# A change to a kernel

A Trainium2 kernel in raw Bass. Each change is traced through the code before it is run; then its result is given, and at the end why.

## The inputs

From the reference program:

~~~python
kernel_name = 'mk_seq_postln_d2_jaxref_r8_f2ff04'
~~~

The reference program's inputs, by name, type and shape:

~~~text
L0_attn_x: float32 [2, 1024, 128]
L0_attn_Wq: float32 [128, 128]
L0_attn_bq: float32 [128]
L0_attn_Wk: float32 [128, 128]
L0_attn_bk: float32 [128]
L0_attn_Wv: float32 [128, 1024]
L0_attn_bv: float32 [1024]
L0_attn_gamma: float32 [128]
L0_attn_beta: float32 [128]
L0_ffn_w1_w: float32 [512, 128]
L0_ffn_w1_s: float32 [512]
L0_ffn_w2_w: float32 [512, 128]
L0_ffn_w2_s: float32 [512]
L0_ffn_h1_w: float32 [512, 512]
L0_ffn_h1_s: float32 [512]
L0_ffn_h2_w: float32 [512, 512]
L0_ffn_h2_s: float32 [512]
L0_ffn_w3_w: float32 [128, 512]
L0_ffn_w3_s: float32 [128]
L1_attn_Wq: float32 [128, 128]
L1_attn_Wk: float32 [128, 128]
L1_attn_Wv: float32 [128, 128]
L1_attn_conv_q: float32 [128, 4]
L1_attn_conv_k: float32 [128, 4]
L1_attn_conv_v: float32 [128, 4]
L1_attn_Wb: float32 [128, 4]
L1_attn_fir_short: float32 [4, 32, 3]
L1_attn_fir_long: float32 [4, 32, 31]
L1_attn_Wg: float32 [128, 4]
L1_attn_bg: float32 [4]
L1_attn_Wl: float32 [128, 12]
L1_attn_bl: float32 [12]
L1_attn_log_temp: float32 [4]
L1_attn_rms_w: float32 [32]
L1_attn_Wo: float32 [128, 128]
L1_ffn_k0: bool [256, 512]
L1_ffn_k1: bool [512, 512]
L1_ffn_k2: bool [512, 128]
L1_ffn_s0: float32 []
L1_ffn_s1: float32 []
L1_ffn_s2: float32 []
~~~

## The kernel

This version passes the check below. Parts that the changes do not touch are left out, as marked.

~~~python
import concourse.bass as bass
from concourse import mybir
from contextlib import ExitStack
F32, F32R, BF16, U8 = mybir.dt.float32, mybir.dt.float32r, mybir.dt.bfloat16, mybir.dt.uint8
ALU = mybir.AluOpType
ACT = mybir.ActivationFunctionType
AX = mybir.AxisListType
P = 128
D = 128
B, S = 2, 1024
NT = B * S // P
GT = 512
GROUPS = B * S // GT
H0 = 8
NH = B * H0
# ... lines 16 to 20 left out
C = 32
CONV, FIRS, FIRL = 4, 3, 31
class Chain:
    def __init__(self, engine, semaphore, base=0):
        self.engine, self.semaphore, self.base, self.n = engine, semaphore, base, 0
# ... lines 26 to 35 left out
def build(nc, dr, out_dram):
    x_dram = dr["L0_attn_x"]
    q_scratch = nc.dram_tensor("q_scratch", (B, P, 3, S), F32, kind="Internal").ap()
    k_scratch = nc.dram_tensor("k_scratch", (B, P, 3, S), F32, kind="Internal").ap()
    with ExitStack() as ctx:
        program(nc, dr, out_dram, x_dram, q_scratch, k_scratch, ctx)
def program(nc, dr, out_dram, x_dram, q_scratch, k_scratch, ctx):
# ... lines 43 to 46 left out
    ps = ctx.enter_context(nc.psum_tensor("ps", [P, 8, 512], F32))
# ... lines 48 to 57 left out
    bc = prep[:].rearrange("p (b c n e) -> p b c n e", b=B, c=4, n=8)
# ... lines 59 to 61 left out
    head_ones, eye32 = sb("head_ones", [P, P]), sb("eye32", [P, C])
# ... lines 63 to 86 left out
    MAXB, RINGB, PVB = 0, 4, 7
# ... lines 88 to 95 left out
    qst, kst = sb("qst", [P, STACKS, S], F32R), sb("kst", [P, STACKS, S], F32R)
# ... lines 97 to 101 left out
    prob = sb("prob", [P, PROBS, S])
# ... lines 103 to 125 left out
    XCOLS = S + CONV - 1
# ... lines 127 to 138 left out
    inv_flat = sb4("inv_flat", [P, B, 3, C * C])
    tT0 = sb4("tT0", [P, 32, 2 * C])
    fir_diag = sb4("fir_diag", [P, TAPS, C])
    mt = tT0[:].rearrange("p a x -> p (a x)").rearrange("p (b c n e) -> p b c n e", b=B, c=4, n=8)
    state = sb4("state", [P, 33, B, C])
    filtered = sb4("filtered", [P, 2, 4, GT])
    ka = sb4("ka", [P, NT, 4, 2, C])
    vk = sb4("vk", [P, NT, 4, 2, C])
    low = sb4("low", [P, 4, NT, C])
    sb4("below_x4", [P, 2 * S])
    xf = sb4("xf", [P, GT])
    x_hi, x_lo = sb4("x_hi4", [P, B, XCOLS], F32R), sb4("x_lo4", [P, B, XCOLS], F32R)
    kq = sb4("kq", [P, 2, B * S])
    vpad = sb4("vpad", [P, B, S + FIRL - 1])
    ks, qs = kq[:, 0, :], kq[:, 1, :]
    rn = xn[:].rearrange("p a n d -> p a (n d)")
    lp, tp, prod = (inv_flat[:, :, i].rearrange("p b (i e) -> p b i e", i=C) for i in range(3))
    filtered_tok = filtered[:].rearrange("p k h (n g e) -> p k g n h e", n=4, g=4)
    blend = low[:].rearrange("p h (a n) e -> p (h a) (n e)", a=1)
    osq, oT = (vk[:, 8 * i:8 * i + 4].rearrange("p n h a e -> p (n h a e)").rearrange("p (i t) -> p i t", i=2) for i in range(2))
    mv3, st63, rs3 = mv, st6, rs
    u_blocks = low[:].rearrange("p h n e -> p (h n e)").rearrange("p (n h d e) -> p n h d e", n=8, h=4, d=2)
    low_dram = nc.dram_tensor("low_dram", (B, 4, 8, 4, C, C), F32, kind="Internal").ap()
    inv_dram = nc.dram_tensor("inv_dram", (B, 4, 8, 4, C, C), F32, kind="Internal").ap()
    def uw(b, r, n, h):
        o = (4 * n + h) * 64
        return inv_flat[r, b].rearrange("p i e -> p (i e)")[:, o:o + 64]
    def rows(ap, g):
        return ap[:, GT * g:GT * g + GT]
    def v_rows(g):
        return vpad[:, g // 2, FIRL - 1 + GT * (g % 2):FIRL - 1 + GT * (g % 2) + GT]
    def heads(ap):
        return ap.rearrange("p (n h e) -> p n h e", h=4, e=C)
    def per_head(ap):
        return ap.rearrange("p n (h o) -> p n h o", o=1).broadcast_to([P, ap.shape[1], 4, C])
    FINAL = (0, 2, 1, 3)
    sub.close()
    blocks = ExitStack()
    def sb_blocks(name, shape, dt=F32):
        return blocks.enter_context(nc.sbuf_tensor(name, shape, dt))
    sb_blocks("below_state", [P, LIVE + 6 * C * C + 2 * C * C + TAPS * C + C])
    tT1 = sb_blocks("tT1", [P, 32, 2 * C])
    sb_blocks("below_kd", [P, C + 4 * S + 4 * S + 4 * S + 2 * S + C])
    kd0 = sb_blocks("kd0", [P, 8, 4, 2, 2, C])
    kd1 = sb_blocks("kd1", [P, 8, 4, 2, 2, C])
    blocks.close()
    tT, kd = (tT0, tT1), (kd0, kd1)
    last_stage = ExitStack()
    def sb5(name, shape, dt=F32):
        return last_stage.enter_context(nc.sbuf_tensor(name, shape, dt))
    sb5("live", [P, LIVE])
    h_hi, h_lo = sb5("h_hi5", [P, 2, FB, GT], F32R), sb5("h_lo5", [P, 2, FB, GT], F32R)
    y_feat = sb5("y_feat5", [P, GT])
    mv4, st64, rs4 = sb5("mv4", [P, GROUPS, 4, 2]), sb5("st64", [P, GROUPS, 4, 6]), sb5("rs4", [P, GROUPS, 4])
    x_lo_flat, wc_flat = x_lo[:].rearrange("p b c -> p (b c)"), wc_parts[:].rearrange("p a i k c -> p (a i k c)")
# ... lines 194 to 200 stand in the diff
        def sem_first(name):
            first_sems.append(sem(name))
            return first_sems[-1]
        x_in = [sem_first(f"x_in{g}") for g in range(GROUPS)]
        ln_weights_in, qk_weights_in, wv_in = sem_first("ln_weights_in"), sem_first("qk_weights_in"), sem_first("wv_in")
        qk_bias_in = sem_first("qk_bias_in")
        bv_in, bv_summed, bv_psum, bv_spread = sem_first("bv_in"), sem_first("bv_summed"), sem_first("bv_psum"), sem_first("bv_spread")
        ident_ready, ones_set, ones_in = sem_first("ident_ready"), sem_first("ones_set"), sem_first("ones_in")
        x_stats_ready, x_rstd_ready, xn_ready = sem_first("stats_ready"), sem_first("rstd_ready"), sem_first("xn_ready")
        xnT_psum, xnT_ready, wv_summed = sem_first("xnT_psum"), sem_first("xnT_ready"), sem_first("wv_summed")
        q_psum, k_psum, v_psum = sem_first("q_psum"), sem_first("k_psum"), sem_first("v_psum")
        q_hi, k_hi, q_lo, k_lo, v_ready = sem_first("q_hi"), sem_first("k_hi"), sem_first("q_lo"), sem_first("k_lo"), sem_first("v_ready")
        first_rows_stored = sem_first("first_rows_stored")
        splits_stored = [sem_first(f"splits_stored{g}") for g in range(GROUPS)]
        stack_in = [sem_first(f"stack_in{p}") for p in range(STACKS)]
        max_psum, max_done = sem_first("max_psum"), sem_first("max_done")
        shift_split, shift_in = sem_first("shift_split"), [sem_first("shift_in0"), sem_first("shift_in1")]
        ring_psum, ring_done = sem_first("ring_psum"), sem_first("ring_done")
        pv_done, folded_ready, out_divided, out_added = sem_first("pv_done"), sem_first("folded_ready"), sem_first("out_divided"), sem_first("out_added")
        dve_step, pool_step = sem("dve_step"), sem("pool_step")
        masks_ready, cleared = sem("masks_ready"), sem("cleared")
        padded, temp_exp = sem("padded"), sem("temp_exp")
        T_BANK, V_BANK = (4, 5, 4, 4), 7
        Q_BANK, K_BANK = (0, 2, 5, 5), (1, 3, 6, 6)
        BV_BANK = 6
        EARLY = 2 * DK0
        def score_step(u, m):
            return 4 * (u + 1) + LAG + m
        def pv_step(u, m):
            return score_step(u, m) + PV_LAG + (u % 2 == 0 and m == 0)
        def shift_step(u):
            return 4 * (u + 1) + 2
        LAST = pv_step(UNITS - 1, 3)
        ring = {}
        for step in range(LAST + 1):
            for u in range(UNITS):
                if shift_step(u) == step:
                    ring["shift", u] = len(ring)
                for m in range(4):
                    if score_step(u, m) == step:
                        ring["score", u, 2 * m] = len(ring)
                        ring["score", u, 2 * m + 1] = len(ring)
        ring_order = sorted(ring, key=ring.get)
        def half_of(columns, half):
            return columns.rearrange("p (j a c) -> p a j c", a=2, c=P)[:, half]
        stats1_ready, rstd1_ready, x1_ready = sem("ln1_stats"), sem("ln1_rstd"), sem("x1_ready")
        stats2_ready, rstd2_ready, x2_ready = sem("ln2_stats"), sem("ln2_rstd"), sem("x2_ready")
        x1T_psum, x1T_hi, x1T_lo = sem("x1T_psum"), sem("x1T_hi"), sem("x1T_lo")
        gate_psum, up_psum = sem("gate_psum"), sem("up_psum")
        gate_silu, h_ready = sem("silu_done"), sem("h_ready")
        hid2_psum = sem("hid_psum")
        hi2_ready, lo2_ready = sem("h_hi_ready"), sem("h_lo_ready")
        y2_psum, y2_scaled, y2T_psum, y2_added = sem("y_psum"), sem("y_scaled"), sem("yT_psum"), sem("y_added")
        again = iter(first_sems)
# ... lines 255 to 271 left out
        tT_zeroed, state_zeroed, kd_zeroed, kd_in = sem4("tT_zeroed"), sem4("state_zeroed"), sem4("kd_zeroed", 2), sem4("kd_in", 2)
# ... lines 273 to 275 left out
        uw_psum, uw_ready, mg_psum, m_ready, g_ready, b_psum, b_ready = (
            sem4("uw_psum"), sem4("uw_ready"), sem4("mg_psum"), sem4("m_ready"), sem4("g_ready"), sem4("b_psum"), sem4("b_ready"))
# ... lines 278 to 293 left out
        def _(sp):
# ... lines 295 to 330 left out
            for r in (48, 112):
                sp.dma_start(kst[r:r + 2, :, :].bitcast(F32), ones_row.rearrange("p (o t) -> p o t", o=1).broadcast_to([2, STACKS, S])).then_inc(ones_in, 16)
# ... lines 333 to 339 left out
            def load_ffn_weights(i):
# ... lines 341 to 343 left out
                elif i < 11:
# ... lines 345 to 350 left out
            for h in range(NH):
# ... lines 352 to 366 left out
                if h == 7:
                    for i, n in enumerate(CONVS):
                        sp.dma_start(wqkv[:, i, :], dr[f"L1_attn_W{n}"]).then_inc(w4_in, 16)
                        sp.dma_start(tap_rows[:, i, :], dr[f"L1_attn_conv_{n}"].rearrange("(o c) k -> o (c k)", o=1).broadcast_to([P, P * CONV])).then_inc(w4_in, 16)
# ... lines 371 to 374 left out
                if h == 8:
# ... lines 376 to 378 left out
                    for dst, name, n in ((gate_bias[:, 0:4], "bg", 4), (gate_bias[:, 4:16], "bl", 12), (temp[:], "log_temp", 4)):
                        sp.dma_start(dst, dr["L1_attn_" + name].rearrange("(o n) -> o n", o=1).broadcast_to([P, n])).then_inc(w4_in, 16)
# ... lines 381 to 393 left out
            for i in range(3):
                sp.dma_start(s_in[:, i:i + 1], dr[f"L1_ffn_s{i}"].rearrange("(o n) -> o n", o=1).broadcast_to([P, 1])).then_inc(signs_in, 16)
            for b in range(B):
# ... lines 397 to 426 left out
        def place_u(engine_copy, eng, b, chunks):
            eng.wait_ge(uw_ready, 4 * b + 4)
# ... lines 429 to 436 left out
        def invert(engine, eng, link, b):
            eng.wait_ge(low_in[b], 16)
            for j in range(C - 1):
                n, m = j + 1, C - 1 - j
                part = prod[:, b, 0:n, 0:m]
                link(engine.tensor_tensor(part, lp[:, b, j + 1:C, j:j + 1].rearrange("p i o -> p o i").broadcast_to([P, n, m]),
                                          tp[:, b, 0:n, j:j + 1].broadcast_to([P, n, m]), ALU.mult))
# ... lines 444 to 451 left out
        def times_beta(engine, eng, g):
            for i, ready, done in ((0, vtok_ready, vb_ready), (1, ktok_ready, kb_ready)):
                eng.wait_ge(ready, g + 1)
                for n in range(4):
                    t = 4 * g + n
                    src = vtok[:, t, :].rearrange("p (h e) -> p h e", h=4) if i == 0 else ka[:, t, :, 0, :]
                    last = engine.tensor_tensor(vk[:, t, :, i, :], src,
                                                gates[:, t, 0:4].rearrange("p (h o) -> p h o", o=1).broadcast_to([P, 4, C]), ALU.mult)
                last.then_inc(done[g // 2], 1)
        def triangles_times_beta(engine, eng, g):
            eng.wait_ge(tri_masked, g + 1)
            t = 4 * g
            for h in range(4):
                tri = low[:, h, t:t + 4, :]
                last = engine.tensor_tensor(tri, tri, gates[:, t:t + 4, h:h + 1].broadcast_to([P, 4, C]), ALU.mult)
            last.then_inc(low_ready[g // 2], 1)
        @block.scalar
        def _(act):
# ... lines 470 to 587 left out
            for g in range(GROUPS):
                for i in range(3):
                    act.wait_ge(conv_psum, 3 * g + i + 1)
                    dst = (rows(ks, g), rows(qs, g), v_rows(g))[i]
# ... lines 592 to 606 left out
            def clear_keys(b):
                nc.scalar.copy(kd[b][:].rearrange("p n h a d e -> p (n h a d e)"), zero[:].broadcast_to([P, 32 * 4 * C])).then_inc(kd_zeroed[b], 1)
# ... lines 609 to 612 left out
            def copy_filtered(k):
                act.wait_ge(fir_psum, 2 - k)
                for h in range(4):
                    nc.scalar.copy(filtered[:, k, h, :], ps[:, FIR_BANK[k] + h, :]).then_inc(fir_copied, 1)
            def copy_filtered_tokens(k):
                for h in range(4):
                    act.wait_ge(fir_tok_psum, 4 * (1 - k) + h + 1)
                    nc.scalar.copy(filtered[:, k, h, :], ps[:, FIR_BANK[k] + h, :]).then_inc(fir_tok_ready, 1)
            def copy_uw(b):
                act.wait_ge(uw_psum, b + 1)
                for k in range(4):
                    nc.scalar.copy(inv_flat[:, b].rearrange("p i e -> p (i e)")[:, 512 * k:512 * k + 512],
                                   ps[:, UW_BANK[b] + k, :]).then_inc(uw_ready, 1)
            def copy_b(b):
                act.wait_ge(b_psum, b + 1)
                for c in range(4):
                    last = nc.scalar.copy(bc[:, b, c], ps[:, B_BANK[b] + c // 2, :].rearrange("p (n d e) -> p n d e", d=2, e=C)[:, :, c % 2, :])
# ... lines 630 to 710 left out
        def _(pool):
# ... lines 712 to 749 left out
            def finish_head(h):
                pool.wait_ge(folded_ready, 2 * h + 2)
                f = folded[:, h % 2]
                link(nc.gpsimd.tensor_tensor(att[:], f[:, :, 0:DK0], rsum[:].rearrange("p (m o) -> p m o", o=1).broadcast_to([P, 8, DK0]), ALU.mult))
# ... lines 754 to 777 left out
            def make_masks(h):
                q = slice(32 * h, 32 * h + 32)
                link(nc.gpsimd.memset(head_ones[q, q], 1.0))
                link(nc.gpsimd.tensor_copy(eye32[q, :], ident[q, q]))
# ... lines 782 to 804 left out
                    pool.wait_ge(out_added, u // 2 - 1)
                    link(make_masks(0))
            for g in range(3):
                rstd2(g, stats1_ready, rstd1_ready, mv, rs)
            finish_head(NH - 2)
            finish_head(NH - 1)
            pool.wait_ge(out_added, NH)
            for h in range(1, 3):
                link(make_masks(h))
            make_masks(3).then_inc(masks_ready, 1)
            pool.wait_ge(masks_ready, 1)
            rstd2(3, stats1_ready, rstd1_ready, mv, rs)
            rstd2(0, stats2_ready, rstd2_ready, mv2, rs2)
            pool.wait_ge(cleared, 1)
            link(nc.gpsimd.memset(xf[:, 0:2 * (CONV - 1)], 0.0))
            for b in range(B):
                link(nc.gpsimd.tensor_copy(x_hi[:, b, 0:CONV - 1], xf[:, 0:CONV - 1]))
                link(nc.gpsimd.tensor_copy(x_lo[:, b, 0:CONV - 1], xf[:, 0:CONV - 1]))
            nc.gpsimd.memset(vpad[:, :, 0:FIRL - 1], 0.0).then_inc(padded, 1)
            for g in range(1, GROUPS):
                rstd2(g, stats2_ready, rstd2_ready, mv2, rs2)
            pool.wait_ge(y2T_psum, GROUPS)
            link(nc.gpsimd.memset(zero[:], 0.0))
            link(nc.gpsimd.memset(tT0[:], 0.0))
            nc.gpsimd.memset(tT1[:], 0.0).then_inc(tT_zeroed, 1)
            start_inverse(nc.gpsimd, link, 0)
            pool.wait_ge(rest_in, 16 * 7)
            eye = eye32[:].rearrange("p (o e) -> p o e", o=1)
            nc.gpsimd.tensor_tensor(fir_diag[:, 0:FIRL, :], eye.broadcast_to([P, FIRL, C]),
                                    fir_l[:].rearrange("p (t o) -> p t o", o=1).broadcast_to([P, FIRL, C]), ALU.mult)
            nc.gpsimd.tensor_tensor(fir_diag[:, FIRL:TAPS, :], eye.broadcast_to([P, FIRS, C]),
                                    fir_s[:].rearrange("p (t o) -> p t o", o=1).broadcast_to([P, FIRS, C]), ALU.mult).then_inc(diag_ready, 1)
            nc.gpsimd.tensor_scalar(wo1[:], wo1[:], rmsw[:, 0:1], None, ALU.mult).then_inc(wo_scaled, 1)
            for g in range(2):
                pool.wait_ge(beta_ready, g + 1)
                times_beta(nc.gpsimd, pool, g)
                triangles_times_beta(nc.gpsimd, pool, g)
            pool.wait_ge(signs_in, 16 * 6)
            link(nc.gpsimd.tensor_scalar(s_sign[:, 0:2], s_in[:, 0:2], 0.0, 2.0, ALU.is_ge, ALU.mult))
            link(nc.gpsimd.tensor_scalar(s_sign[:, 0:2], s_sign[:, 0:2], -1.0, None, ALU.add))
            link(nc.gpsimd.tensor_tensor(s_out[:, 0:2], s_in[:, 0:2], s_sign[:, 0:2], ALU.mult))
            link(nc.gpsimd.tensor_scalar(s_out[:, 2:3], s_in[:, 2:3], 8.0, None, ALU.mult))
            link(nc.gpsimd.tensor_tensor(s_out[:, 2:3], s_out[:, 2:3], s_out[:, 0:1], ALU.mult))
            link(nc.gpsimd.tensor_tensor(s_out[:, 2:3], s_out[:, 2:3], s_out[:, 1:2], ALU.mult))
            link(nc.gpsimd.tensor_scalar(s_twice[:], s_sign[:, 1:2], 2.0, None, ALU.mult))
            link(nc.gpsimd.memset(s_neg[:], -1.0))
            nc.gpsimd.tensor_tensor(s_neg[:, 0:1], s_neg[:, 1:2], s_sign[:, 1:2], ALU.mult).then_inc(scalars_ready, 1)
            invert(nc.gpsimd, pool, link, 0)
            for b in range(B):
                pool.wait_ge(low_stored[b], 64)
            nc.gpsimd.memset(low[:], 0.0).then_inc(low_zeroed, 1)
            pool.wait_ge(mix_done, 1)
            pool.wait_ge(g_ready, 1)
            for g in FINAL:
                last = nc.gpsimd.tensor_tensor(vtok[:, 4 * g:4 * g + 4, :].rearrange("p n (h e) -> p n h e", h=4),
# ... lines 860 to 870 stand in the diff
                nc.gpsimd.tensor_tensor(v4, v4, filtered_tok[:, 1, g], ALU.add).then_inc(local_ready, 1)
            def rstd(i, stats, mvt, rst, ready):
                g = FINAL[i]
                pool.wait_ge(stats, i + 1)
                link(nc.gpsimd.tensor_scalar(rst[:, g, :], mvt[:, g, :, 1], LN_EPS, None, ALU.add))
                nc.gpsimd.tensor_tensor(rst[:, g, :], rst[:, g, :], neg_half[:, 0:4], ALU.pow).then_inc(ready, 1)
            for i in range(3):
                rstd(i, stats_ready, mv3, rs3, rstd_ready)
            rstd(3, stats_ready, mv3, rs3, rstd_ready)
            for i in range(GROUPS):
                rstd(i, stats5_ready, mv4, rs4, rstd5_ready)
        @block.vector
        def _(dve):
            link = Chain(dve, dve_step)
            def row_stats(g, ready, st, mvt):
                if ready is stats1_ready:
                    dve.wait_ge(out_added, 4 * g + 4)
                for n in range(4):
                    last = nc.vector.bn_stats(st[:, g, n, :], X[:, 4 * g + n, :])
                link(last)
                for n in range(4):
                    last = nc.vector.bn_aggr(mvt[:, g, n, :], st[:, g, n, :])
                last.then_inc(ready, 1)
            def normalise_rows2(g, rstd, ready, mvt, rst):
                dve.wait_ge(rstd, g + 1)
                for n in range(4):
                    tile = X[:, 4 * g + n, :]
                    last = nc.vector.tensor_scalar(tile, tile, mvt[:, g, n, 0:1], rst[:, g, n:n + 1], ALU.subtract, ALU.mult)
                last.then_inc(ready, 1)
            def split_x1(g):
                dve.wait_ge(x1T_hi, g + 1)
                nc.vector.tensor_tensor(x1t_lo[:], ps[:, 1, :], x1t_hi[:].bitcast(F32), ALU.subtract).then_inc(x1T_lo, 1)
            def gate_up(g, o):
                dve.wait_ge(gate_silu, 4 * g + o + 1)
                dve.wait_ge(up_psum, 4 * g + o + 1)
                nc.vector.scalar_tensor_tensor(hf[:, o, :], ps[:, 4 + o, :], ffn_scale[:, 1, o:o + 1], hf[:, o, :],
                                               ALU.mult, ALU.mult).then_inc(h_ready, 1)
            def rest(g, layer, o):
                dve.wait_ge(hi2_ready, 12 * g + 4 * layer + o + 1)
                nc.vector.tensor_tensor(h2_lo[:, layer, o, :], hf[:, o, :], h2_hi[:, layer, o, :].bitcast(F32), ALU.subtract).then_inc(lo2_ready, 1)
            def add_y(g):
                dve.wait_ge(y2T_psum, g + 1)
                x4 = X[:, 4 * g:4 * g + 4, :].rearrange("p n d -> p (n d)")
                nc.vector.tensor_tensor(x4, x4, ps[:, 7, :], ALU.add).then_inc(y2_added, 1)
            def split_x(g):
                dve.wait_ge(xhi_ready, g + 1)
                cols = slice(CONV - 1 + GT * (g % 2), CONV - 1 + GT * (g % 2) + GT)
                nc.vector.tensor_tensor(x_lo[:, g // 2, cols], ps[:, 0, :], x_hi[:, g // 2, cols].bitcast(F32), ALU.subtract).then_inc(xlo_ready, 1)
            def square(g, i):
                dve.wait_ge(silu_done, 3 * g + i + 1)
                if g >= 1:
                    dve.wait_ge(ss_psum, 2 * g - 1 + i)
                t = rows((ks, qs)[i], g)
                nc.vector.tensor_tensor(sq[:, i, :], t, t, ALU.mult).then_inc(sq_ready, 1)
            def normalise(g, i):
                dve.wait_ge(rn_ready, 2 * g + i + 1)
                t = rows((ks, qs)[i], g)
                nc.vector.tensor_tensor(t, t, rn[:, i, :], ALU.mult).then_inc(normed, 1)
            def gate_logits(g):
# ... lines 930 to 934 left out
                nc.vector.tensor_tensor(gates[:, n4, 4:8], gp[:, :, 4:8], bias[:, :, 0:4].broadcast_to([P, 4, 4]), ALU.add)
                link(nc.vector.tensor_tensor(mixw[:, n4, :], gp[:, :, 8:20], bias[:, :, 4:16].broadcast_to([P, 4, 12]), ALU.add))
                for j in range(3):
                    last = nc.vector.tensor_tensor(mixw[:, n4, j:12:3], mixw[:, n4, j:12:3],
                                                   temp[:].rearrange("p (o h) -> p o h", o=1).broadcast_to([P, 4, 4]), ALU.mult)
# ... lines 940 to 943 left out
                nc.vector.tensor_tensor(logits, logits, gm.rearrange("p (a o) -> p a o", o=1).broadcast_to([P, 16, 3]),
# ... lines 945 to 950 left out
            def masks(g):
                dve.wait_ge(tri_psum, g + 1)
                n4 = slice(4 * g, 4 * g + 4)
                def mask4(m):
                    return m[:].rearrange("p (a o e) -> p a o e", a=1, o=1).broadcast_to([P, 4, 4, C])
# ... lines 956 to 990 left out
            def values(g):
                b, half = g // 2, g % 2
                dve.wait_ge(v_psum, g + 1)
                nc.vector.tensor_tensor(vp[:, 8 * b:8 * b + 8, 4 * half:4 * half + 4, 0:DK0],
                                        ps[:, V_BANK, :].rearrange("p (t h e) -> p h t e", t=4, e=DK0),
                                        bv_all[:].rearrange("p (h o e) -> p h o e", o=1, e=DK0).broadcast_to([P, 8, 4, DK0]), ALU.add).then_inc(v_ready, 1)
# ... lines 997 to 1008 left out
            def row_max(u, j):
# ... lines 1010 to 1013 left out
                pair = ps[:, MAXB + 2 * (s % 2):MAXB + 2 * (s % 2) + 2, :].rearrange("p c t -> p (c t)")
                nc.vector.tensor_reduce(nmx[:, u % 2, j:j + 1], pair, AX.X, ALU.max, negate=True).then_inc(max_done, 1)
# ... lines 1016 to 1071 left out
                    rest(g, 1, o)
                if g >= 1:
                    normalise_rows2(g - 1, rstd2_ready, x2_ready, mv2, rs2)
                rest(g, 2, 0)
                if g + 1 < GROUPS:
                    split_x1(g + 1)
                else:
                    split_x(0)
                for o in range(1, FB):
                    rest(g, 2, o)
                if g + 1 < GROUPS:
                    gate_up(g + 1, 0)
                    gate_up(g + 1, 1)
            dve.wait_ge(temp_exp, 1)
            dve.wait_ge(w4_in, 16 * W4_LOADS)
            gate_logits(0)
            split_x(1)
            square(0, 0)
            add_y(GROUPS - 1)
            square(0, 1)
            dve.wait_ge(y2_added, GROUPS)
            row_stats(GROUPS - 1, stats2_ready, st62, mv2)
            gate_sigmoids(0)
            normalise(0, 0)
            normalise_rows2(GROUPS - 1, rstd2_ready, x2_ready, mv2, rs2)
            normalise(0, 1)
            start_inverse(nc.vector, link, 1)
            for g in range(1, GROUPS):
                gate_logits(g)
                if g + 1 < GROUPS:
                    split_x(g + 1)
                square(g, 0)
                square(g, 1)
                if g == 1:
                    dve.wait_ge(masks_ready, 1)
                masks(g - 1)
                if g >= 3:
                    triangles_times_beta(nc.vector, dve, g - 1)
                    times_beta(nc.vector, dve, g - 1)
                gate_sigmoids(g)
                normalise(g, 0)
                normalise(g, 1)
            masks(3)
            triangles_times_beta(nc.vector, dve, 3)
            times_beta(nc.vector, dve, 3)
            dve.wait_ge(gates_exp, GROUPS)
            logits = mixw[:].rearrange("p n (h j) -> p (n h) j", j=3)
            gs = gsum[:].rearrange("p n h -> p (n h)")
            nc.vector.tensor_scalar(keep_local[:], gates[:, :, 4:8], -1.0, 1.0, ALU.mult, ALU.add)
            link(nc.vector.tensor_reduce(gs, logits, AX.X, ALU.add))
            link(nc.vector.reciprocal(gs, gs))
            link(nc.vector.tensor_tensor(gs, gs, keep_local[:].rearrange("p n h -> p (n h)"), ALU.mult))
            nc.vector.tensor_tensor(logits, logits, gs.rearrange("p (a o) -> p a o", o=1).broadcast_to([P, 4 * NT, 3]),
                                    ALU.mult).then_inc(mix_done, 1)
            invert(nc.vector, dve, link, 1)
# ... lines 1127 to 1141 stand in the diff
                g = FINAL[i]
                n4 = slice(4 * g, 4 * g + 4)
                for k in range(2):
                    part = filtered_tok[:, k, g]
                    last = nc.vector.tensor_tensor(part, part, per_head(mixw[:, n4, 2 - k:12:3]), ALU.mult)
                last.then_inc(weighted, 1)
            place_u(nc.vector.tensor_copy, dve, 0, (2, 3))
            transitions(0)
            dve.wait_ge(fir_tok_ready, 8)
            weigh(0)
            weigh(1)
            weigh(2)
            weigh(3)
            dve.wait_ge(signs_in, 16 * 6)
            nc.vector.tensor_tensor(sw0[:], k0[:, 0, :], k0[:, 1, :], ALU.subtract)
            place_u(nc.vector.tensor_copy, dve, 1, (2, 3))
            transitions(1)
            def blend_global(i):
                g = FINAL[i]
                dve.wait_ge(o_psum, i // 2 + 1)
                for a in range(2):
                    src = ps[:, 4 + 2 * (i // 2):6 + 2 * (i // 2), 256 * a + P * (i % 2):256 * a + P * (i % 2) + P]
                    last = nc.vector.tensor_tensor(heads(blend[:, g, :])[:, :, 2 * a:2 * a + 2, :], src.rearrange("p k (n e) -> p n k e", e=C),
                                                   per_head(gates[:, 4 * g:4 * g + 4, 4:8])[:, :, 2 * a:2 * a + 2, :], ALU.mult)
                last.then_inc(gated, 1)
            def blend_local(i):
                g = FINAL[i]
                dve.wait_ge(gated, i + 1)
                dve.wait_ge(local_ready, i + 1)
                nc.vector.tensor_tensor(blend[:, g, :], blend[:, g, :], vtok[:, 4 * g:4 * g + 4, :].rearrange("p n d -> p (n d)"), ALU.add).then_inc(blended, 1)
            def sum_squares(i):
                g = FINAL[i]
                dve.wait_ge(osq_ready, i + 1)
                nc.vector.tensor_reduce(oss[:, g, :], osq[:, i % 2, :].rearrange("p (a e) -> p a e", e=C), AX.X, ALU.add).then_inc(oss_ready, 1)
            def scale_o(i):
                g = FINAL[i]
                dve.wait_ge(ors_ready, i + 1)
                b3 = blend[:, g, :].rearrange("p (a e) -> p a e", e=C)
                nc.vector.tensor_tensor(b3, b3, ors[:, g, :].rearrange("p (a o) -> p a o", o=1).broadcast_to([P, 16, C]), ALU.mult).then_inc(o_scaled, 1)
            def add_y4(i):
                g = FINAL[i]
                dve.wait_ge(y_psum, i + 1)
                x4 = X[:, 4 * g:4 * g + 4, :].rearrange("p n d -> p (n d)")
                nc.vector.tensor_tensor(x4, x4, ps[:, Y4_BANK, :], ALU.add).then_inc(y4_added, 1)
            def statistics(i, added, st, mvt, ready):
                g = FINAL[i]
                dve.wait_ge(added, i + 1)
                for n in range(4):
                    last = nc.vector.bn_stats(st[:, g, n, :], X[:, 4 * g + n, :])
                link(last)
                for n in range(4):
                    last = nc.vector.bn_aggr(mvt[:, g, n, :], st[:, g, n, :])
                last.then_inc(ready, 1)
            def normalise_rows(i, rstd, mvt, rst, ready):
                g = FINAL[i]
# ... lines 1197 to 1222 left out
            dve.wait_ge(b_ready, B)
            for j in range(STEPS):
                added = bc[:, :, j % 4, j // 4, :]
                if j == 0:
                    nc.vector.tensor_copy(state[:, 1], added).then_inc(state_ready, 1)
                else:
                    dve.wait_ge(state_psum, j)
                    nc.vector.tensor_tensor(state[:, j + 1], ps[:, j % 2, 0:B * C].rearrange("p (b e) -> p b e", b=B), added,
# ... lines 1231 to 1292 left out
        def _(pe):
# ... lines 1294 to 1466 left out
            def row_scores(u, j):
# ... lines 1468 to 1475 left out
                nc.tensor.matmul(ps[:, bank + 1, :], qst[64:112, p, P * k:P * k + P], kst[64:112, p, GT:S],
# ... lines 1477 to 1587 left out
                if g >= 1:
                    triangles(g - 1)
                conv(g, 2)
                if g >= 1:
                    k_to_tokens(g - 1)
                sums(g, 1)
            v_to_tokens(GROUPS - 1)
            triangles(GROUPS - 1)
            k_to_tokens(GROUPS - 1)
            def filter_values(k, taps):
                for t in taps:
                    for i in range(16):
                        h, g = i % 4, (i + i // 4) % 4
                        f = slice(32 * h, 32 * h + 32)
                        off = GT * (g % 2) + (0, FIRL - FIRS)[k] + t
                        last = nc.tensor.matmul(ps[32 * g:32 * g + 32, FIR_BANK[k] + h, :], fir_diag[f, (0, FIRL)[k] + t, :], vpad[f, g // 2, off:off + GT],
                                                start=(t == 0), stop=(t == (FIRL, FIRS)[k] - 1), skip_group_check=True)
                return last
            def filtered_to_tokens(k):
                for h in range(4):
                    pe.wait_ge(fir_copied, 4 * (1 - k) + h + 1)
                    for n in range(4):
                        last = nc.tensor.transpose(ps[:, FIR_BANK[k] + h, P * n:P * n + P], filtered[:, k, h, P * n:P * n + P], ident[:])
                    last.then_inc(fir_tok_psum, 1)
            pe.wait_ge(diag_ready, 1)
            pe.wait_ge(att_ready, GROUPS)
            filter_values(1, range(FIRS)).then_inc(fir_psum, 1)
            pe.wait_ge(ktok_ready, GROUPS)
            pe.wait_ge(ln_done, 2 * GROUPS)
            pe.wait_ge(gates_biased, GROUPS)
            filter_values(0, range(8))
            filtered_to_tokens(1)
            filter_values(0, range(8, FIRL)).then_inc(fir_psum, 1)
            def pair(p):
                return slice(64 * p, 64 * p + 64)
            def times_inverse(b):
                pe.wait_ge(inv_in[b], 4 * 16)
                pe.wait_ge(vb_ready[b], 2)
                pe.wait_ge(kb_ready[b], 2)
                for n in range(8):
                    for h in range(4):
                        for p in range(2):
                            r = pair(p)
                            last = nc.tensor.matmul(ps[r, UW_BANK[b] + n // 2, (4 * (n % 2) + h) * 64:(4 * (n % 2) + h) * 64 + 64], tT[b][r, 8 * h + n, :],
                                                    vk[r, 8 * b + n, h].rearrange("p a e -> p (a e)"), start=True, stop=True)
                last.then_inc(uw_psum, 1)
            def inputs_of_state(b):
                pe.wait_ge(u_placed, 2 * b + 2)
                for n in range(8):
                    for p in range(2):
                        r = pair(p)
                        for h in range(4):
                            last = nc.tensor.matmul(ps[32 * h:32 * h + 32, B_BANK[b] + p, 2 * C * n:2 * C * n + 2 * C],
                                                    ka[r, 8 * b + n, h, 0, :], u_blocks[r, n, h].rearrange("p d e -> p (d e)"), start=True, stop=True)
                last.then_inc(b_psum, 1)
# ... lines 1643 to 1653 stand in the diff
                o = 256 * (h // 2) + P * b + C * (n % 4)
                return 4 + 2 * (n // 4) + h % 2, slice(o, o + C)
            def begin_outputs(b, n, pairs_of_heads=(0, 1)):
                for h in range(2 * pairs_of_heads[0], 2 * pairs_of_heads[-1] + 2):
                    bank, cols = o_place(b, n, h)
                    for p in range(2):
                        r = pair(p)
                        last = nc.tensor.matmul(ps[r, bank, cols], kd[b][r, n, h, 1].rearrange("p d e -> p (d e)"), uw(b, r, n, h)[:, 0:32],
                                                start=(b == 0 and n % 4 == 0 and h < 2), stop=False, skip_group_check=True)
                return last
            pe.wait_ge(fir_tok_ready, 4)
            def keep_busy(bank, n):
                for _ in range(n):
                    nc.tensor.matmul(ps[:, bank, :], sw1[:, 0, 0:P], sw1[:, 1, :], start=True, stop=True)
            pe.wait_ge(signs_ready, 1)
            keep_busy(7, 4)
            filtered_to_tokens(0)
# ... lines 1671 to 1691 stand in the diff
                return ps[32 * c:32 * c + 32, bank, cols]
            def outputs(n, i):
                for b in range(B):
                    for h in range(4):
                        f, c = slice(32 * h, 32 * h + 32), (h + i) % 4
                        last = nc.tensor.matmul(o_region(b, n, c, h), qs[f, chunk(8 * b + n, c)], state[f, 4 * n + c, b, :], start=False,
                                                stop=True, skip_group_check=True)
                return last
            pe.wait_ge(g_ready, B)
            pe.wait_ge(m_ready, B)
            pe.wait_ge(b_ready, B)
            def o_to_features(i, tiles):
                g = FINAL[i]
                pe.wait_ge(o_scaled, i + 1)
                if i >= 1:
                    pe.wait_ge(oT_ready, i)
                for n in tiles:
                    last = nc.tensor.transpose(ps[:, OT_BANK, P * n:P * n + P], blend[:, g, P * n:P * n + P], ident[:])
                if tiles[-1] == 3:
                    last.then_inc(oT_psum, 1)
            def project(i, tiles):
                pe.wait_ge(oT_ready, i + 1)
                if i >= 1:
                    pe.wait_ge(y4_added, i)
                for n in tiles:
                    last = nc.tensor.matmul(ps[:, Y4_BANK, P * n:P * n + P], oT[:, i % 2, P * n:P * n + P], wo1[:], start=True, stop=True)
                if tiles[-1] == 3:
                    last.then_inc(y_psum, 1)
            pe.wait_ge(wo_scaled, 1)
            for j in range(1, STEPS):
                n, c = j // 4, j % 4
                pe.wait_ge(state_ready, j)
                for b in range(B):
                    for h in range(4):
                        f = slice(32 * h, 32 * h + 32)
                        last = nc.tensor.matmul(ps[f, j % 2, C * b:C * b + C], mt[f, b, c, n, :], state[f, j, b, :], start=True, stop=True)
                last.then_inc(state_psum, 1)
                if j == 4:
                    pe.wait_ge(o_begun, 1)
                if j == 20:
                    pe.wait_ge(o_begun, 2)
                if n >= 1:
                    last = outputs(n - 1, c)
                if 1 <= j < 4:
                    for t in ((0, 1), (2,), (3,))[j - 1]:
                        begun = begin_outputs(1, t)
                if 4 <= j < 20:
                    begun = begin_outputs(c // 2, 3 + n, (c % 2,))
                if j < 28:
                    keep_busy(3, 1)
                if j == 3 or j == 19:
                    begun.then_inc(o_begun, 1)
                if j == 19:
                    last.then_inc(o_psum, 1)
                if j == 30:
                    last.then_inc(o_piece, 1)
                if j == 26:
                    o_to_features(0, (0, 1))
                if j == 27:
                    o_to_features(0, (2, 3))
                if j == 28:
                    project(0, (0, 1))
                if j == 29:
                    project(0, (2, 3))
            pe.wait_ge(state_ready, STEPS)
            outputs(6, 3).then_inc(o_piece, 1)
            for i in range(4):
                pe.wait_ge(o_piece, i + 1)
                outputs(7, i).then_inc(o_psum if i == 3 else o_piece, 1)
            o_to_features(1, (0, 1, 2, 3))
            keep_busy(0, 3)
            def x3_transposes(i):
                g = FINAL[i]
                pe.wait_ge(x3_ready, i + 1)
                if i == 0:
                    pe.wait_ge(oT_ready, 2)
                for n in range(4):
                    last = nc.tensor.transpose(ps[:, X3T_BANK[i], P * n:P * n + P], X[:, 4 * g + n, :], ident[:])
                last.then_inc(x3T_psum, 1)
            def first(i):
                pe.wait_ge(x3T_hi, i + 1)
                pe.wait_ge(x3T_lo, i + 1)
                for o in range(FB):
                    if o == Y4_BANK and i < 3:
                        pe.wait_ge(y4_added, i + 2)
                    w = sw0[:, P * o:P * o + P]
                    nc.tensor.matmul(ps[:, o, :], w, xt_lo, start=True, stop=False)
                    nc.tensor.matmul(ps[:, o, :], w, xt_hi, start=False, stop=True).then_inc(hid_psum[0], 1)
            def hidden(i, o):
                if o == 2 and i == 0:
                    pe.wait_ge(gated, GROUPS)
                if o == 2 and i >= 1:
                    pe.wait_ge(y5_added, i)
                for k in range(FB):
                    if o == 0:
                        pe.wait_ge(lo_ready, 8 * i + k + 1)
                    w = sw1[:, k, P * o:P * o + P]
                    nc.tensor.matmul(ps[:, 4 + o, :], w, h_lo[:, 0, k, :], start=(k == 0), stop=False)
                    last = nc.tensor.matmul(ps[:, 4 + o, :], w, h_hi[:, 0, k, :], start=False, stop=(k == FB - 1))
                last.then_inc(hid_psum[1], 1)
            def y_to_tokens(i):
                pe.wait_ge(y5_scaled, i + 1)
                for n in range(4):
                    last = nc.tensor.transpose(ps[:, 6, P * n:P * n + P], y_feat[:, P * n:P * n + P], ident[:])
                last.then_inc(y5T_psum, 1)
            project(1, (0, 1, 2, 3))
            keep_busy(0, 4)
            x3_transposes(0)
            keep_busy(0, 6)
# ... lines 1801 to 1828 left out
def kernel(**inputs):
# ... lines 1830 to 1834 left out
    for name, a in inputs.items():
# ... lines 1836 to 1838 left out
        elif name.startswith("L0_ffn") and name.endswith("_w"):
            a = a.T
        elif name.startswith("L0_ffn") and name.endswith("_s") and a.size > 128:
            a = a.reshape(-1, 128).T
        elif a.ndim == 0:
# ... lines 1844 to 1847 left out
    out = nc.dram_tensor("out", (B * S, D), _mybir.dt.float32, kind="ExternalOutput").ap()
    build(nc, dr, out)
    r = _run(nc, [arrays], core_ids=[0])
    return r.results[0]["out"].reshape(B, S, D)
~~~

## The check

Each version is built for the chip and then run in the instruction-level simulator with its race detector on. The run must end, and the outputs must be finite and agree with the reference within bounds. A version can fail by a data race, a semaphore race, a deadlock, NaN or inf, wrong values, a read of memory that it has not written, or a refusal by the build. The simulator fills memory that was never written with NaN and refuses most reads of bytes that still belong to an earlier tile.

## Change 1, to the kernel above

~~~diff
--- before.py
+++ after.py
@@ -194,7 +194,7 @@
     sw1 = wc_flat[:, 0:FB * FH].rearrange("p (k n) -> p k n", k=FB)
     sw2 = wc_flat[:, FB * FH:FB * FH + FB * D].rearrange("p (k n) -> p k n", k=FB)
     xt_hi, xt_lo = x_lo_flat[:, GT:2 * GT], x_lo_flat[:, 2 * GT:3 * GT]
-    FIR_BANK, UW_BANK, MG_BANK, B_BANK = (0, 4), (4, 0), (0, 4), (4, 0)
+    FIR_BANK, UW_BANK, MG_BANK, B_BANK = (0, 4), (4, 0), (0, 0), (6, 6)
     OT_BANK, Y4_BANK, X3T_BANK = 2, 3, (2, 1, 1, 1)
     with nc.Block() as block:
         first_sems = []
@@ -860,11 +860,10 @@
                                                vtok[:, 4 * g:4 * g + 4, :].rearrange("p n (h e) -> p n h e", h=4),
                                                per_head(mixw[:, 4 * g:4 * g + 4, 0:12:3]), ALU.mult)
             link(last)
+            pool.wait_ge(uw_psum, B)
+            nc.gpsimd.memset(state[:, 0], 0.0).then_inc(state_zeroed, 1)
+            pool.wait_ge(g_ready, 2)
             for i, g in enumerate(FINAL):
-                if i == 2:
-                    pool.wait_ge(uw_psum, B)
-                    nc.gpsimd.memset(state[:, 0], 0.0).then_inc(state_zeroed, 1)
-                    pool.wait_ge(g_ready, 2)
                 v4 = vtok[:, 4 * g:4 * g + 4, :].rearrange("p n (h e) -> p n h e", e=C)
                 pool.wait_ge(weighted, i + 1)
                 link(nc.gpsimd.tensor_tensor(v4, v4, filtered_tok[:, 0, g], ALU.add))
@@ -1127,15 +1126,16 @@
             def transitions(b):
                 dve.wait_ge(mg_psum, b + 1)
                 def product(c, a):
-                    pair = ps[:, MG_BANK[b] + 2 * (c // 2):MG_BANK[b] + 2 * (c // 2) + 2, :].rearrange("p k (n x) -> p (k n) x", x=4 * C)
+                    both = ps[:, MG_BANK[b]:MG_BANK[b] + 4, :].rearrange("p (k q) (n x) -> p k q n x", q=2, x=4 * C)
                     o = 2 * C * a + C * (c % 2)
-                    return pair[:, :, o:o + C]
+                    return both[:, :, c // 2, :, o:o + C]
                 for c in range(4):
-                    last = nc.vector.tensor_tensor(mt[:, b, c], eye32[:].rearrange("p (o e) -> p o e", o=1).broadcast_to([P, 8, C]),
+                    last = nc.vector.tensor_tensor(mt[:, b, c].rearrange("p (k n) e -> p k n e", k=2),
+                                                   eye32[:].rearrange("p (k o e) -> p k o e", k=1, o=1).broadcast_to([P, 2, 4, C]),
                                                    product(c, 0), ALU.subtract)
                 last.then_inc(m_ready, 1)
                 for c in range(4):
-                    q = qs[:, S * b:S * b + S].rearrange("p (n c t) -> p c n t", n=8, c=4)[:, c]
+                    q = qs[:, S * b:S * b + S].rearrange("p (k n c t) -> p c k n t", k=2, n=4, c=4)[:, c]
                     last = nc.vector.tensor_tensor(q, q, product(c, 1), ALU.subtract)
                 last.then_inc(g_ready, 1)
             def weigh(i):
@@ -1643,11 +1643,11 @@
             def transition_products(b):
                 pe.wait_ge(kd_in[b], 4 * 16)
                 for n in range(8):
-                    pe.wait_ge(uw_ready, 4 * b + n // 2 + 1)
+                    pe.wait_ge(uw_ready, 4 * b + 2 * (n // 4) + 2)
                     for p in range(2):
                         r = pair(p)
                         for h in range(4):
-                            last = nc.tensor.matmul(ps[32 * h:32 * h + 32, MG_BANK[b] + 2 * p + n // 4, 4 * C * (n % 4):4 * C * (n % 4) + 4 * C],
+                            last = nc.tensor.matmul(ps[32 * h:32 * h + 32, MG_BANK[b] + 2 * (n // 4) + p, 4 * C * (n % 4):4 * C * (n % 4) + 4 * C],
                                                     uw(b, r, n, h)[:, 32:64], kd[b][r, n, h].rearrange("p a d e -> p (a d e)"), start=True, stop=True)
                 last.then_inc(mg_psum, 1)
             def o_place(b, n, h):
@@ -1671,21 +1671,18 @@
             times_inverse(0)
             pe.wait_ge(fir_tok_ready, 8)
             transition_products(0)
-            keep_busy(7, 5)
+            keep_busy(5, 5)
             inputs_of_state(0)
-            keep_busy(7, 8)
+            keep_busy(5, 3)
             pe.wait_ge(m_ready, 1)
             pe.wait_ge(g_ready, 1)
+            for n in range(4):
+                begin_outputs(0, n)
             times_inverse(1)
             pe.wait_ge(b_ready, 1)
             transition_products(1)
-            keep_busy(3, 5)
+            keep_busy(7, 6)
             inputs_of_state(1)
-            keep_busy(3, 2)
-            pe.wait_ge(m_ready, 2)
-            pe.wait_ge(g_ready, 2)
-            for n in range(4):
-                begin_outputs(0, n)
             pe.wait_ge(state_zeroed, 1)
             def o_region(b, n, c, h):
                 bank, cols = o_place(b, n, h)
~~~

### Trace

1. Hunks in order.
   - Constants: `MG_BANK` (0,4)→(0,0), `B_BANK` (4,0)→(6,6). `FIR_BANK` (0,4) and `UW_BANK` (4,0) stay.
   - Pool: the wait on `uw_psum`, the `state[:, 0]` memset and the wait on `g_ready` 2 move ahead of the `weighted` loop.
   - DVE `transitions`: the PSUM view becomes four banks as (k q), and `mt`, `eye32` and `qs` are viewed as [P,2,4,C].
   - PE `transition_products`: the bank becomes base + 2*(n//4) + p, and the wait becomes 4b+2*(n//4)+2.
   - PE sequence: `keep_busy` banks and counts change, `begin_outputs(0, 0..3)` moves ahead of `times_inverse(1)`, and the waits `m_ready, 2` and `g_ready, 2` go from that place.

2. Bank use on PE.
   - `filtered_to_tokens(0)`: 0–3.
   - `times_inverse(0)`: 4–7.
   - `transition_products(0)`: 0–3.
   - `keep_busy(5,5)`: 5.
   - `inputs_of_state(0)`: 6,7.
   - `keep_busy(5,3)`: 5.
   - `begin_outputs(0,0..3)`: `4 + 2 * (n // 4) + h % 2`, so 4,5.
   - `times_inverse(1)`: 0–3.
   - `transition_products(1)`: 0–3.
   - `keep_busy(7,6)`: 7.
   - `inputs_of_state(1)`: 6,7.

   Each reuse needs the previous reader to have finished.

3. Can `transition_products(0)` overwrite banks ACT still reads? `pe.wait_ge(fir_tok_ready, 8)` precedes it: four copies for k=1, then four for k=0. Banks 0–3 are free. Its operand comes from `inv_flat`: for n=0..3, columns (4n+h)*64 end at 1024, which are copies k=0,1, and the wait is 0+0+2=2. For n=4..7 the wait is 4, which covers columns 1024–2047.

4. Does `keep_busy(5,5)` hit bank 5 while `copy_uw(0)` reads it? The last wait of step 3 was `uw_ready` ≥ 4, so ACT has read 4,5,6,7. This also frees 6,7 for `inputs_of_state(0)` and 4,5 for `begin_outputs`. The body of `place_u` is left out, but its first line waits for all four `uw_ready` increments. The before version ran `keep_busy(7, 5)` ahead of `u_placed`, where nothing would have protected a reader of bank 7 in `place_u` with chunks (2,3). That fits a source in `inv_flat`.

5. Does the b=1 pass write banks 0–3 under DVE's reads for b=0? DVE reads them in `product`. PE waits for `m_ready` 1 and `g_ready` 1 before `times_inverse(1)`. Both increments sit on the last instruction of their four, and the Trainium skill's PSUM page states the VectorE queue is strict FIFO, so all eight reads are done.

6. New overlap: UW and MG of b=1 share banks 0–3.
   - For n=0..3, PE writes MG into banks 0+2*0+p = 0,1. The wait is 4+0+2=6, so `copy_uw(1)` has finished k=0,1, which read `UW_BANK[1] + k` = 0,1. ACT may still read 2,3, which are different banks.
   - For n=4..7 the target is 2,3 and the wait is 8, so all copies are done.
   - With the old 2*p+n//4 numbering, n=0 would have touched bank 2 early. The renumbering closes this.

   The operands of b=1 for n<4 likewise lie in copies k=0,1.

7. Banks 6,7 a second time. `copy_b(0)` reads `B_BANK[b] + c // 2` = 6,7. `pe.wait_ge(b_ready, 1)` stands before `transition_products(1)`, hence before `keep_busy(7,6)` and `inputs_of_state(1)`. The tail of `copy_b` carrying the increment is left out; `b_ready` is waited to B, one per batch. During `copy_b(0)` PE touches only banks 5, 4 and 0–3.

8. `begin_outputs` early: are its bytes and bits right?
   - It reads `kd[0]`, covered by `kd_in[0]` in `transition_products(0)`, and `uw(0,...)[:, 0:32]`, covered by `uw_ready` 4.
   - `start` is true for n=0, h=0 and 1, both p, so all four quadrants of banks 4 and 5 are cleared; later groups use disjoint columns.
   - Would anything in between clear those bits again? `times_inverse(1)`, `transition_products(1)`, `keep_busy(7,6)` and `inputs_of_state(1)` all carry start=True, but on 0–3, 6 and 7. Nothing reaches 4 or 5 before `begin_outputs(1, t)` and `outputs`, which use start=False.

9. The removed waits for `m_ready` 2 and `g_ready` 2. After `state_zeroed`, PE still has `pe.wait_ge(g_ready, B)`, `m_ready` B and `b_ready` B before the state loop. So from j=1 on the state matmuls into banks 0,1 and `keep_busy(3,1)` follow `transitions(1)`'s reads of 0–3. At j=4, `begin_outputs(0, 4, ...)` writes banks 6,7 after `copy_b(1)`. At j=19 it still fills 6,7 for n=7, unaffected.

10. DVE indices. `both` is bank 2k+q, column 128n+x. `product(c,a)` takes q=c//2, k=n//4 and o=64a+32(c%2). PE put p=c//2 at 2*(n//4)+p, with x over (a d e). At c=3, a=1, chunk n=5: bank 3, columns 128+96..128+127, equal on both sides. `mt[:, b, c]` splits n=8 into (2,4). `qs` with (k n c t) = 2,4,4,32 gives offset 512k+128n+32c+t, the old 128*(4k+n)+32c+t.

11. Are these operands legal? Three free dims on each operand and one PSUM input. `values` already issues a DVE tensor_tensor with [P,8,4,DK0] operands from PSUM. The step from bank 0 to bank 2 is 1024 fp32 within the same partition. `eye32` broadcasts with steps of 0 over k and n. Shapes agree as [P,2,4,32].

12. Pool: can the hoisted waits form a cycle?
   - `uw_psum` 2 needs `times_inverse(1)`, which needs `m_ready`/`g_ready` 1, `inv_in[1]`, `vb_ready[1]` and `kb_ready[1]`. Of these `inv_in[1]` comes by a load in left-out lines, and DVE did `invert(1)` and the products for g=2,3; Pool's products for g=0,1 are earlier in its own stream.
   - `g_ready` 2 needs DVE past `weigh(0..3)` and `place_u(1)`. `weigh` shows no wait on `local_ready`, and its `fir_tok_ready` 8 comes from ACT and PE.
   - PE's `state_zeroed` wait follows `inputs_of_state(1)`, while the memset needs only `uw_psum` 2, raised earlier. `mg_psum` 2 is also raised before that wait.
   - DVE first needs `local_ready` in `blend_local`, later.

   No loop closes.

13. The Pool data. `state[:, 0]` is still zeroed only after `uw_psum` B, so a reader of `tT1` over those bytes is finished. `v4` keeps `link(last)` and `weighted, i + 1` for every i. `u_blocks` is shared by both batches: `uw_ready` 8 requires `times_inverse(1)`, issued after `inputs_of_state(0)`, and the skill's PSUM page has matmuls complete in program order.

14. Weighing. The riskiest new access is `transition_products(1)` writing banks 0–3, from which ACT is copying UW. `uw_ready, 4 * b + 2 * (n // 4) + 2` closes it together with the renumbered banks. Banks 6,7 are closed by `b_ready` 1, and the dropped waits by the pair with B before the loop. The residue is the left-out ACT and `place_u` lines. No printed line yields a fault, so the forecast is a pass.

Verdict before the run: it passes the check (chance of passing: 87 in 100).

### Result

The version passed the check. It also gave the right result on a Trainium2 chip.

## Why change 1 passed

A near version failed with a data race:

~~~text
PsumBankConflict: PSUM bank conflict (core 0): Activation READ(ps) and the earlier PE WRITE(ps) both use PSUM bank 4, partitions 0-31, and nothing orders them: the earlier instruction is PE instruction #3690 and engine Activation is only synchronized with PE instructions through #3681.
Prior Instruction I-8423 :  PE Matmult out=[dt.float32@ps_set+2080:[[4096, 64], [1, 32]]] in=[dt.float32@inv_flat_set+256:[[6144, 64], [1, 32]], dt.float32@kd0_set+576:[[4096, 64], [1, 64]]] start_tensor_calc=False stop_tensor_calc=False tile_size=(64, 64) tile_position=(0, 0) 
[cut]
~~~

From that version to this one:

~~~diff
--- before.py
+++ after.py
@@ -195,5 +195,5 @@
     sw2 = wc_flat[:, FB * FH:FB * FH + FB * D].rearrange("p (k n) -> p k n", k=FB)
     xt_hi, xt_lo = x_lo_flat[:, GT:2 * GT], x_lo_flat[:, 2 * GT:3 * GT]
-    FIR_BANK, UW_BANK, MG_BANK, B_BANK = (0, 4), (4, 0), (0, 0), (4, 4)
+    FIR_BANK, UW_BANK, MG_BANK, B_BANK = (0, 4), (4, 0), (0, 0), (6, 6)
     OT_BANK, Y4_BANK, X3T_BANK = 2, 3, (2, 1, 1, 1)
     with nc.Block() as block:
@@ -1672,20 +1672,16 @@
             pe.wait_ge(fir_tok_ready, 8)
             transition_products(0)
-            keep_busy(7, 5)
+            keep_busy(5, 5)
             inputs_of_state(0)
-            keep_busy(7, 3)
+            keep_busy(5, 3)
             pe.wait_ge(m_ready, 1)
             pe.wait_ge(g_ready, 1)
-            for n in range(4, 8):
+            for n in range(4):
                 begin_outputs(0, n)
             times_inverse(1)
             pe.wait_ge(b_ready, 1)
             transition_products(1)
-            keep_busy(5, 6)
+            keep_busy(7, 6)
             inputs_of_state(1)
-            pe.wait_ge(m_ready, 2)
-            pe.wait_ge(g_ready, 2)
-            for n in range(4):
-                begin_outputs(0, n)
             pe.wait_ge(state_zeroed, 1)
             def o_region(b, n, c, h):
@@ -1737,7 +1733,7 @@
                     for t in ((0, 1), (2,), (3,))[j - 1]:
                         begun = begin_outputs(1, t)
-                if 4 <= j < 20 and c % 2 == 1:
-                    begun = begin_outputs(1, 3 + n, (c // 2,))
-                elif 4 <= j < 28:
+                if 4 <= j < 20:
+                    begun = begin_outputs(c // 2, 3 + n, (c % 2,))
+                if j < 28:
                     keep_busy(3, 1)
                 if j == 3 or j == 19:
~~~

The place most easily broken is PE writing output partials while Activation still copies B out of the same PSUM banks.

In the near version `B_BANK` was (4, 4), and `begin_outputs(0, n)` for n = 0..3, which goes to banks 4 and 5, came after `inputs_of_state(1)` behind `m_ready` 2 and `g_ready` 2 only. Those count DVE work done without a wait for `copy_b(1)`, so nothing ordered it after `copy_b(1)`. The blamed write at ps+2080 is bank 4, column 32; inv_flat+256 and kd0+576 give n = 1, h = 0, b = 0. Eight matmuls for n = 0 put #3681 just before `begin_outputs`, which fits the last matmul of `inputs_of_state(1)`. The Activation reader is not printed; it is likely `copy_b(1)`.

Here B sits in 6 and 7, and n = 0..3 goes to 4 and 5 earlier, after `uw_ready` 4. Batch 0's chunks 4..7 start at j = 4, behind `pe.wait_ge(b_ready, B)`. `pe.wait_ge(b_ready, 1)` guards 6 and 7 between the batches. The starting kernel had batch 1's B in banks 0 and 1, and `b_ready` 1 before 4 and 5 were reused.

The deciding rule, that two engines need an ordering on one bank and quadrant, stands in the message and in the Trainium skill's PSUM page.

The trace in hindsight. The forecast was right. Steps 7 and 9 decided it: banks 6 and 7 are guarded by `b_ready` 1 between the batches and by `b_ready` B before j = 4. Step 4 rested on the left-out body of `place_u`, step 7 on the unprinted tail of `copy_b`, and step 12 on the left-out load behind `inv_in[1]` and the unprinted Activation order. The pass settles these doubts for the checker: no race and no deadlock was found. The correct result on the chip adds one run there, not a proof of every schedule.

To carry over. When PSUM banks are reassigned and a write is moved, list each bank's last reader by engine and check that the waits in front of the write, directly or through another engine that waited for that reader, order it after that reader. `m_ready` 2 and `g_ready` 2 from DVE say nothing about Activation's `copy_b(1)`, for which DVE had not waited.
